# A change to a kernel

A Trainium2 kernel in raw Bass. Each change is traced through the code before it is run; then its result is given, and at the end why.

## The inputs

From the reference program:

~~~python
kernel_name = 'mk_vit_tower_cls_d1_tok_img1024_r4_1208ae'
~~~

The reference program's inputs, by name, type and shape:

~~~text
x: float32 [8, 64, 256, 4]
cls_tok: float32 [1, 1, 256]
L0_tok_Wq_w: float32 [64, 64]
L0_tok_Wq_b: float32 [64]
L0_tok_Wk_w: float32 [64, 64]
L0_tok_Wk_b: float32 [64]
L0_tok_Wv_w: float32 [64, 64]
L0_tok_Wv_b: float32 [64]
L0_tok_w_bias: float32 [256, 256]
L0_tok_out_w: float32 [256, 256]
L0_tok_out_b: float32 [256]
L0_tok_ln_g: float32 [256]
L0_tok_ln_b: float32 [256]
L0_tok_local_mask: bool [256, 256]
L0_attn_w_qkv: float32 [256, 3072]
L0_attn_reattn_w: float32 [16, 16]
L0_attn_ln_gamma: float32 [16]
L0_attn_ln_beta: float32 [16]
L0_attn_w_out: float32 [1024, 256]
L0_attn_b_out: float32 [256]
L0_ffn_w_gate: float32 [1024, 256]
L0_ffn_w_up: float32 [1024, 256]
L0_ffn_w_down: float32 [256, 1024]
~~~

## The kernel

This version passes the check below. Parts that the changes do not touch are left out, as marked.

~~~python
from contextlib import ExitStack
import concourse.bass as bass
from concourse import mybir
F32 = mybir.dt.float32
BF16 = mybir.dt.bfloat16
U8 = mybir.dt.uint8
U32 = mybir.dt.uint32
ALU = mybir.AluOpType
ACT = mybir.ActivationFunctionType
AX = mybir.AxisListType.X
P = 128
B = 8
T = 256
TT = T // P
M = 256
MC = M // P
# ... lines 17 to 19 left out
HP = H // 2
# ... lines 21 to 28 left out
NO = HP // 2
FI = 1024
# ... lines 31 to 35 left out
QMAX = 127.0
QEPS = 1e-5
# ... lines 38 to 53 left out
        self.sem, self.n = sem, len(steps)
        self.order = {s: i + 1 for i, s in enumerate(steps)}
        assert len(self.order) == self.n
    def at(self, b, step):
        return b * self.n + self.order[step]
    def before(self, b, step):
        return b * self.n + self.order[step] - 1
def is_(b, n):
    return isinstance(b, int) and b == n
def build(nc, t):
    with ExitStack() as ctx:
        def sb(name, shape, dt=F32):
            return ctx.enter_context(nc.sbuf_tensor(name, shape, dt))
        def sem(name):
            return ctx.enter_context(nc.semaphore(name))
        def stage(name, steps):
            return Stage(sem(name), steps)
# ... lines 71 to 91 left out
        w_gate = sb("w_gate", [P, MC, FI], BF16)
        w_up = sb("w_up", [P, MC, FI], BF16)
# ... lines 94 to 99 left out
        xt = sb("xt", [P, MC, T])
        xr = sb("xr", [P, TT, M])
        kv = sb("kv", [P, TT, MC, 2, P])
        th = sb("th", [P, MC, T])
# ... lines 104 to 132 left out
        sqb = sb("sqb", [P, 2, 1024])
# ... lines 134 to 138 left out
        an = sb("an", [P, TT, HP, AW, 2])
# ... lines 140 to 151 left out
        obias = sb("obias", [P, HP])
        ot = sb("ot", [P, HP, T + 1])
        otc = sb("otc", [P, HP, B])
# ... lines 155 to 159 left out
        rs_f = sb("rs_f", [P, TT])
        xf = xn
# ... lines 162 to 169 stand in the diff
        s2 = sb("s2", [P, TT])
        s2u = sb("s2u", [P, TT])
        cd = sb("cd", [P, TT])
# ... lines 173 to 176 left out
        big = [ctx.enter_context(nc.psum_tensor(f"big{i}", [P, 1024], F32)) for i in range(3)]
        small = ctx.enter_context(nc.psum_tensor("small", [P, 1024], F32))
        bank = [big[2][:, 0:512], big[2][:, 512:1024], small[:, 0:512], small[:, 512:1024]]
        projected = [big[2], small]
        def mix_place(n):
            return big[(n + 2) % 3]
# ... lines 183 to 189 stand in the diff
        s_w3 = sem("s_w3")
        s_xt = sem("s_xt")
        s_xr = sem("s_xr")
        s_sh = [[sem(f"s_sh{slot}{part}") for part in range(2)] for slot in range(2)]
# ... lines 194 to 204 stand in the diff
        setup_dve = stage("setup_dve", [
            "ones", "nh", "er", "ack", "hbq", "cst", "cag", "cve", "wb", "cn", "ct",
# ... lines 207 to 209 left out
        setup_act = stage("setup_act", ["ew", "qc"])
        setup_pe = stage("setup_pe", ["ct", "q", "k", "v", "z", "tot"])
        setup_pool = stage("setup_pool", ["crs"] + [(x, i) for i in range(3) for x in ("r", "w", "c")])
        pairs, grps, mixes = range(HP), range(NGRP), range(NMIX)
        pe_a = stage("pe_a", [("kv", 0), ("kv", 1), "q", "den", "num", "h", "xt"])
        act_a = stage("act_a", [("ek", 0), ("ek", 1), "tanh", "xt"])
        dve_a = stage("dve_a", [("kv", 0), ("kv", 1), "rd", "t", "y", "h1", ("st", 0), ("st", 1), ("ag", 0),
                                ("ag", 1), "ve", ("n", 0), ("n", 1), ("st2", 0), ("st2", 1), ("ag2", 0),
                                ("ag2", 1), "ve2", ("n2", 0), ("n2", 1)])
        pool_a = stage("pool_a", ["res", ("ekv", 0), ("ekv", 1), "rs", "g", "b", "rs2"])
        pool_h = stage("pool_h", ["hold"])
        pool_x = stage("pool_x", ["xnv"])
        pool_r = stage("pool_r", [x for n in mixes for x in [(y, n) for y in ("x", "yy", "w")]
                                  + (["qx", "qyy", "qw", "cyy", "cw"] if n == 4 else [])])
        pe_s = stage("pe_s", [("qk", 0), "class", ("s", 0), ("qk", 1)]
                     + [x for p in pairs[1:] for x in ([("qk", p + 1)] if p < HP - 1 else []) + [("s", p)]] + ["pt"])
        act_s = stage("act_s", [("q", 0)] + [x for p in pairs for x in
                      ([("q", p + 1)] if p < HP - 1 else []) + [("e", p)] + ([("eck", p // 2)] if p % 2 else [])
                      ] + ["eq"])
        finish = ["tot", "r", "pck", ("p", 0)]
        dve_s = stage("dve_s", ["sck", "sq", "mq", "nq"]
# ... lines 231 to 254 left out
        ff = ffn_stages("f", TT)
        fc = ffn_stages("fc", 1)
# ... lines 257 to 289 left out
        def _(sp):
            def load(b):
# ... lines 292 to 295 left out
                if not is_(b, 0):
                    sp.dma_start(xt[:], t["x_t"][b]).then_inc(s_xt, 16)
# ... lines 298 to 310 left out
            def store(b):
                for tt in range(TT):
                    sp.wait_ge(ff["dve"].sem, ff["dve"].at(b, ("o", tt)))
                    sp.dma_start(out_d[b, 1 + tt * P:1 + (tt + 1) * P, :], h3[:, tt, :]).then_inc(s_out, 16)
            def iteration(b, do_scores, do_mixer):
# ... lines 316 to 318 left out
                if do_mixer:
# ... lines 320 to 322 left out
            sp.dma_start(xt[:], t["x_t"][0]).then_inc(s_xt, 16)
# ... lines 324 to 337 left out
            sp.wait_ge(fc["dve"].sem, fc["dve"].at(0, ("o", 0)))
            sp.dma_start(out_d[:, 0, :], h3[0:B, 0, :]).then_inc(s_out, 16)
            sp.wait_ge(s_out, 16 * (B * TT + 1))
# ... lines 341 to 349 stand in the diff
                    last.then_inc(pe_a.sem, 1)
            def mixer_q(b):
                if not is_(b, 0):
                    pe.wait_ge(dve_s.sem, dve_s.at(b - 1, "pckt"))
                for c in range(MC):
                    last = mm(bank[2][:, c * T:(c + 1) * T], w_q_tok[:], xt[:, c, :], start=True, stop=True)
                last.then_inc(pe_a.sem, 1)
            def mixer_sums(b):
                pe.wait_ge(act_a.sem, act_a.at(b, ("ek", 1)))
                pe.wait_ge(dve_a.sem, dve_a.at(b, ("kv", 1)))
                if not is_(b, 0) and not is_(b, 1):
                    pe.wait_ge(act_o.sem, act_o.at(b - 2, ("o", 1, NO - 1)))
# ... lines 362 to 369 left out
            def mixer_out(b):
                pe.wait_ge(dve_a.sem, dve_a.at(b, "y"))
                pe.wait_ge(act_a.sem, act_a.at(b, "tanh"))
# ... lines 373 to 379 left out
            def mixer_turn(b):
                for tt in range(TT):
                    pe.wait_ge(dve_a.sem, dve_a.at(b, ("n2", tt)))
                    if tt == 0 and not is_(b, 0):
                        pe.wait_ge(dve_r.sem, dve_r.at(b - 1, "ca"))
                    for c in range(MC):
# ... lines 386 to 392 stand in the diff
                    pe.wait_ge(setup_dve.sem, setup_dve.at(0, "mean"))
                def class_scores():
                    if not is_(b, 0):
                        pe.wait_ge(dve_r.sem, dve_r.at(b - 1, ("a", NMIX - 3)))
                    for it in range(TT):
                        for c in range(MC):
                            mm(big[1][:, it * H:(it + 1) * H], xnt[:, c, it * P:(it + 1) * P],
                               u_q[:, c, :], start=(c == 0), stop=(c == MC - 1))
                    for c in range(MC):
                        last = mm(big[1][0:H, 64:64 + T], u_k[:, c, :], xnt[:, c, :],
                                  start=(c == 0), stop=(c == MC - 1))
                    last.then_inc(pe_s.sem, 1)
                def qk(p):
                    if p >= 2:
                        pe.wait_ge(act_s.sem, act_s.at(b, ("q", p - 2)))
                    elif p == 1:
                        if not is_(b, 0):
                            pe.wait_ge(dve_o.sem, dve_o.at(b - 1, ("h3", 0)))
                    elif not is_(b, 0):
# ... lines 412 to 418 left out
                def dots(p):
                    pe.wait_ge(act_s.sem, act_s.at(b, ("q", p)))
                    if p >= 2:
                        pe.wait_ge(act_s.sem, act_s.at(b, ("e", p - 2)))
                    elif p == 1:
                        pe.wait_ge(dve_s.sem, dve_s.at(b, "sq"))
                    elif not is_(b, 0):
                        pe.wait_ge(dve_r.sem, dve_r.at(b - 1, ("a", NMIX - 1)))
                    for it in range(TT):
                        for j in range(2):
                            last = mm(big[p % 2][:, (j * TT + it) * T:(j * TT + it + 1) * T],
# ... lines 430 to 435 left out
                if first_project:
                    first_project()
                dots(0)
                qk(1)
# ... lines 440 to 445 stand in the diff
                pe.wait_ge(dve_s.sem, dve_s.at(b, "sq"))
                for it in range(TT):
# ... lines 448 to 464 left out
            def mix_heads(b, n):
                it, jt, hf = group(n)
# ... lines 467 to 473 stand in the diff
                    pe.wait_ge(act_s.sem, act_s.at(b, ("e", HP - 1)))
                    if not is_(b, B - 1):
                        pe.wait_ge(dve_a.sem, dve_a.at(b + 1, "y"))
                    else:
                        pe.wait_ge(act_o.sem, act_o.at(b - 1, ("o", 1, NO - 1)))
# ... lines 479 to 483 left out
            def values(b, tt, hf):
                if (tt, hf) == (0, 0):
                    pe.wait_ge(pool_x.sem, pool_x.at(b, "xnv"))
                    if not is_(b, 0):
                        pe.wait_ge(ff["dve"].sem, ff["dve"].at(b - 1, ("o", 0)))
                elif (tt, hf) == (0, 1):
                    if not is_(b, 0):
                        pe.wait_ge(ff["dve"].sem, ff["dve"].at(b - 1, ("o", 1)))
                    else:
                        pe.wait_ge(act_v.sem, act_v.at(b, (0, 0)))
                elif (tt, hf) == (1, 0):
# ... lines 495 to 502 left out
            def attend(b, it, g):
                cols = slice(0, P + 2) if it == 0 else mixed(it)
                n = cols.stop - cols.start
                if g == 0:
                    pe.wait_ge(dve_r.sem, dve_r.at(b, "ca" if it == 0 else ("a", NMIX - 1)))
                    if it == 0:
                        if is_(b, 0):
                            pe.wait_ge(setup_dve.sem, setup_dve.at(0, "one_col"))
                        pe.wait_ge(act_v.sem, act_v.at(b, (1, 1)))
                if it == 1 and g == 1 and not is_(b, B - 1) and not is_(b, B - 2):
                    pe.wait_ge(dve_a.sem, dve_a.at(b + 2, ("kv", 0)))
                if it == 0 and g == 1 and not is_(b, B - 1):
                    pe.wait_ge(act_a.sem, act_a.at(b + 1, "xt"))
                if g >= 2:
                    pe.wait_ge(act_o.sem, act_o.at(b, ("o", it, g - 2)))
                for q in range(2):
                    for j in range(2):
                        h = 4 * g + 2 * q + j
                        for jt in range(TT):
                            last = mm(o_bank(it, g)[j * DH:(j + 1) * DH, q * T:q * T + n],
                                      v[:, jt, h * DH:(h + 1) * DH], an[:, jt, h // 2, cols, h % 2],
                                      start=(jt == 0), stop=(jt == TT - 1))
                last.then_inc(pe_o.sem, 1)
            def project(b, it):
                pe.wait_ge(act_o.sem, act_o.at(b, ("o", it, NO - 1)))
                if it == 1 and not is_(b, B - 1):
                    pe.wait_ge(dve_s.sem, dve_s.at(b + 1, "pckt"))
                    if not is_(b, B - 2):
                        pe.wait_ge(act_a.sem, act_a.at(b + 2, "tanh"))
                dst = bank[2][:, it * M:(it + 1) * M]
                for p in range(HP):
                    mm(dst, ot[:, p, in_ot(it)], w_out[:, p, :], start=(p == 0), stop=False)
# ... lines 535 to 558 stand in the diff
                                          w[:, c, hf * 512:(hf + 1) * 512], start=(c == 0), stop=(c == MC - 1))
                        last.then_inc(st["pe"].sem, 1)
                def turn_h(tt):
                    pe.wait_ge(st["dve"].sem, st["dve"].at(b, ("r2", tt)))
                    if tt and not is_(b, B - 1):
                        pe.wait_ge(act_v.sem, act_v.at(b + 1, (0, 0)))
                    elif tt:
                        pe.wait_ge(st["dve"].sem, st["dve"].at(b, ("o", tt - 1)))
                    elif st is fc:
                        pe.wait_ge(ff["dve"].sem, ff["dve"].at(B - 1, ("o", 1)))
                    for k in range(FK):
                        last = nc.tensor.transpose(bank3_bf[:, k * P:k * P + rows], hq[0:rows, k * P:(k + 1) * P],
                                                   ident_bf[0:rows, 0:rows])
                    last.then_inc(st["pe"].sem, 1)
                def down(tt):
                    pe.wait_ge(st["act"].sem, st["act"].at(b, ("ht", tt)))
                    for k in range(FK):
                        last = mm(bank[3][0:rows, 0:M], hqt[:, k, 0:rows], w_down[:, k, :],
                                  start=(k == 0), stop=(k == FK - 1))
                    last.then_inc(st["pe"].sem, 1)
                return turn_x, gate_up, turn_h, down
# ... lines 580 to 613 left out
            def iteration(b, do_scores, do_mixer):
                mix_heads(b, 3)
                if not is_(b, 0):
                    ffn(b - 1, ff, P, TT)[-1](1)
# ... lines 618 to 625 left out
                if do_scores:
                    mixer_turn(b + 1)
                attend(b, 0, 0)
# ... lines 629 to 647 stand in the diff
                project(b, 1)
                turn_h(0)
                if do_mixer:
                    mixer_out(b + 2)
                down(0)
                turn_x(1)
                gate_up(1)
                if do_scores:
                    begin_mixing(b + 1)
                turn_h(1)
                if not do_scores:
                    down(1)
            pe.wait_ge(s_w1, 16 * len(SETUP_MIXER))
            mixer_kv(0)
            mixer_q(0)
            setup_turn_class()
            mixer_sums(0)
            mixer_out(0)
            setup_class_qk()
# ... lines 667 to 675 stand in the diff
            begin_mixing(0)
            iteration(0, True, True)
# ... lines 678 to 685 left out
            turn_x, gate_up, turn_h, down = ffn(0, fc, B, 1)
            turn_x(0)
            gate_up(0)
            turn_h(0)
            down(0)
        @block.scalar
        def _(act):
            A = nc.scalar.activation
            def mixer_tanh(b):
# ... lines 695 to 699 left out
                A(th[:], bank[2][:, :].rearrange("p (c l) -> p c l", c=MC), ACT.Tanh, bias=half_bq[:, 0:1],
                  scale=0.5).then_inc(act_a.sem, 1)
            def mixer_exp(b):
                for st in range(TT):
                    act.wait_ge(dve_a.sem, dve_a.at(b, ("kv", st)))
                    A(kv[:, st, :, 0, :], kv[:, st, :, 0, :], ACT.Exp).then_inc(act_a.sem, 1)
            def mixer_turned(b):
                act.wait_ge(pe_a.sem, pe_a.at(b, "xt"))
                if not is_(b, 0):
                    act.wait_ge(pe_s.sem, pe_s.at(b - 1, ("s", HP - 1)))
# ... lines 710 to 712 left out
            def scores(b, before_last=None):
                def q(p):
                    act.wait_ge(pe_s.sem, pe_s.at(b, ("qk", p)))
                    A(qk_t[:, p % 2, :, :], projected[p % 2][:, :].rearrange("p (w l) -> p w l", w=2)[:, :, 0:T],
                      ACT.Copy).then_inc(act_s.sem, 1)
                q(0)
                for p in pairs:
                    g = p // 2
                    if p < HP - 1:
                        q(p + 1)
                    elif before_last:
                        before_last()
                    act.wait_ge(dve_s.sem, dve_s.at(b, ("nb", p)))
                    if not (is_(b, 0) and g < 2):
                        act.wait_ge(s_sh[g % 2][p % 2], 16 * 2 * (b * 2 + g // 2))
                    for j in range(2):
                        for it in range(TT):
                            h = 2 * p + j
                            last = A(pst[:, g % 2, h % GH, it, :],
                                     big[p % 2][:, (j * TT + it) * T:(j * TT + it + 1) * T], ACT.Exp,
                                     bias=nb[:, h, it:it + 1], scale=SCALE, accum_out=sums[:, h, it:it + 1])
                    last.then_inc(act_s.sem, 1)
                    if p % 2:
                        act.wait_ge(dve_s.sem, dve_s.at(b, ("d", g)))
                        hs = slice(g * GH, (g + 1) * GH)
                        A(eck[:, hs, :], dck[:, hs, :], ACT.Exp).then_inc(act_s.sem, 1)
                act.wait_ge(dve_s.sem, dve_s.at(b, "nq"))
                if not is_(b, 0):
                    act.wait_ge(pe_r.sem, pe_r.at(b - 1, "ca"))
                A(pq[:], sqc[:], ACT.Exp, bias=nq[:, 0:1], scale=SCALE, accum_out=sumq[:, 0:1]).then_inc(act_s.sem, 1)
            def square(b, n):
# ... lines 744 to 746 left out
                if n < 2 and not is_(b, 0):
                    act.wait_ge(ff["dve"].sem, ff["dve"].at(b - 1, ("r2", n)))
                A(sqb[:, n % 2, :], mix_place(n)[:, :], ACT.Square, scale=0.5).then_inc(act_r.sem, 1)
            def root(b, n):
# ... lines 751 to 753 left out
                A(y0[:, n % 2, :], var[:, n % 2, :], ACT.Ln, bias=eps_re[:, 0:1]).then_inc(act_r.sem, 1)
                act.wait_ge(act_r.sem, act_r.at(b, ("ln", n)))
                A(y0[:, n % 2, :], y0[:, n % 2, :], ACT.Exp, scale=-0.5).then_inc(act_r.sem, 1)
            def begin_mixing(b):
# ... lines 758 to 763 left out
                A(s257, bank[2][0:H, 64:64 + T + 1], ACT.Square, scale=0.5).then_inc(act_r.sem, 1)
                square(b, 1)
            def mix(b, do_scores):
                for n in mixes[1:]:
# ... lines 768 to 774 left out
                    elif n == 3:
                        act.wait_ge(pe_r.sem, pe_r.at(b, "cv"))
                        A(cvar, bank[3][0:H, 0:T + 1], ACT.Identity, bias=eps_re[0:H, 0:1]).then_inc(act_r.sem, 1)
                        A(cln, bank[3][0:H, 0:T + 1], ACT.Ln, bias=eps_re[0:H, 0:1]).then_inc(act_r.sem, 1)
                        act.wait_ge(act_r.sem, act_r.at(b, "cln"))
                        A(cln, cln, ACT.Exp, scale=-0.5).then_inc(act_r.sem, 1)
                        act.wait_ge(dve_r.sem, dve_r.at(b, "qv"))
                        A(qln[:], qvar[:], ACT.Ln, bias=eps_re[:, 0:1]).then_inc(act_r.sem, 1)
                        act.wait_ge(act_r.sem, act_r.at(b, "qln"))
                        A(qy0[:], qln[:], ACT.Exp, scale=-0.5).then_inc(act_r.sem, 1)
# ... lines 785 to 788 left out
                    elif n == 6:
                        attend(b, 0, 0)
                for g in range(1, NO):
                    attend(b, 0, g)
            def attend(b, it, g):
                act.wait_ge(pe_o.sem, pe_o.at(b, ("o", it, g)))
                if g == 0 and not is_(b, 0):
                    act.wait_ge(pool_o.sem, pool_o.at(b - 1, "oc"))
                    act.wait_ge(pe_o.sem, pe_o.at(b - 1, ("out", it)))
                if it == 0:
                    for q in range(2):
                        p = 2 * g + q
                        last = A(obias[:, p:p + 1], o_bank(it, g)[:, q * T + ONE:q * T + ONE + 1], ACT.Copy,
                                 scale=beta[:, p:p + 1])
                    last.then_inc(act_o.sem, 1)
                    act.wait_ge(act_o.sem, act_o.at(b, ("ob", g)))
                dst = slice(0, P + 1) if it == 0 else in_ot(it)
                n = dst.stop - dst.start
                for q in range(2):
                    p = 2 * g + q
                    last = A(ot[:, p, dst], o_bank(it, g)[:, q * T:q * T + n], ACT.Identity, bias=obias[:, p:p + 1],
                             scale=gamma[:, p:p + 1])
                last.then_inc(act_o.sem, 1)
            def values(b, tt, hf):
                if (tt, hf) == (0, 0) and not is_(b, 0):
                    act.wait_ge(pe_o.sem, pe_o.at(b - 1, ("o", 1, NO - 1)))
                act.wait_ge(pe_v.sem, pe_v.at(b, (tt, hf)))
# ... lines 816 to 828 stand in the diff
                if tt:
                    act.wait_ge(st["pe"].sem, st["pe"].at(b, ("dn", tt - 1)))
                A(hqt[:, :, 0:rows], bank3_bf[:, 0:FK * P].rearrange("p (k l) -> p k l", k=FK)[:, :, 0:rows],
                  ACT.Copy).then_inc(st["act"].sem, 1)
            def iteration(b, do_scores, do_mixer):
                mix(b, do_scores)
                if do_scores:
# ... lines 836 to 852 stand in the diff
            for dst, src in SETUP_ACT:
                act.dma_start(dst, src).then_inc(s_w2, 16)
# ... lines 855 to 857 left out
            A(ew_t[:], ew_t[:], ACT.Exp).then_inc(setup_act.sem, 1)
# ... lines 859 to 861 left out
            A(v[:, 0, :], big[0][:, :], ACT.Copy).then_inc(setup_act.sem, 1)
            mixer_turned(0)
            scores(0)
# ... lines 865 to 868 left out
            for b in range(1, B - 2):
                iteration(b, True, True)
# ... lines 871 to 877 stand in the diff
            V = nc.vector
            def norm_stats(b, st, src, rows, tiles, stats, mv, ve, names):
                s, a, e = names
                c, r = slice(tiles[0], tiles[-1] + 1), slice(0, rows)
                for tt in tiles:
                    V.bn_stats(stats[r, tt, :], src[r, tt, :]).then_inc(st.sem, 1)
                dve.wait_ge(st.sem, st.at(b, (s, tiles[-1])))
                V.memset(ve[r, c], 0.0)
                for tt in tiles:
                    V.bn_aggr(mv[r, tt, :], stats[r, tt, :]).then_inc(st.sem, 1)
                dve.wait_ge(st.sem, st.at(b, (a, tiles[-1])))
                V.tensor_scalar(ve[r, c], mv[r, c, 1], EPS_LN, None, ALU.add).then_inc(st.sem, 1)
            def norm_apply(b, st, src, dst, rows, tiles, mv, rs, pool_st, pool_step):
                dve.wait_ge(pool_st.sem, pool_st.at(b, pool_step))
                r = slice(0, rows)
                for tt in tiles:
                    V.tensor_scalar(dst[r, tt, :], src[r, tt, :], mv[r, tt, 0:1], rs[r, tt:tt + 1],
                                    ALU.subtract, ALU.mult).then_inc(st.sem, 1)
            def mixer_in(b):
                if not is_(b, 0):
                    dve.wait_ge(pe_a.sem, pe_a.at(b - 1, "num"))
                for st in range(TT):
                    dve.wait_ge(pe_a.sem, pe_a.at(b, ("kv", st)))
                    V.tensor_tensor(kv[:, st, :, :, :].rearrange("p c a d -> p c (a d)"),
                                    bank[st][:, :].rearrange("p (c x) -> p c x", c=MC),
                                    b_kv[:, :].unsqueeze(1).to_broadcast([P, MC, 2 * P]), ALU.add)\
                        .then_inc(dve_a.sem, 1)
            def mixer_y(b):
                th_f, yt_f = th[:].rearrange("p c l -> p (c l)"), yt[:].rearrange("p c l -> p (c l)")
# ... lines 907 to 911 left out
                dve.wait_ge(act_a.sem, act_a.at(b, "tanh"))
                V.scalar_tensor_tensor(out=th_f, in0=th_f, scalar=1.0, in1=yt_f, op0=ALU.add, op1=ALU.mult)\
# ... lines 914 to 918 left out
            def mixer_out(b):
# ... lines 920 to 923 left out
                V.tensor_tensor(h2[:].rearrange("p t m -> p (t m)"), bank[2][:, :],
                                xr[:].rearrange("p t m -> p (t m)"), ALU.add).then_inc(dve_a.sem, 1)
                dve.wait_ge(dve_a.sem, dve_a.at(b, "h1"))
                norm_stats(b, dve_a, h2, P, range(TT), st_a, mv_a, ve_a, ("st", "ag", "ve"))
            def mixer_first_norm(b):
                norm_apply(b, dve_a, h2, h2, P, range(TT), mv_a, rs_a, pool_a, "rs")
            def mixer_stats(b):
                dve.wait_ge(pool_a.sem, pool_a.at(b, "b"))
# ... lines 932 to 938 stand in the diff
                    .then_inc(dve_s.sem, 1)
                V.tensor_copy(sqc[:, 0:T], big[1][0:H, 64:64 + T]).then_inc(dve_s.sem, 1)
# ... lines 941 to 944 left out
                if first:
                    first()
                def finish_group(g):
                    hs = slice(g * GH, (g + 1) * GH)
                    dve.wait_ge(act_s.sem, act_s.at(b, ("eck", g)))
                    V.tensor_tensor(tot[:, hs, :], sums[:, hs, :], eck[:, hs, :], ALU.add).then_inc(dve_s.sem, 1)
# ... lines 951 to 965 left out
                for p in pairs:
                    hs = slice(2 * p, 2 * p + 2)
                    dve.wait_ge(pe_s.sem, pe_s.at(b, ("s", p)))
                    V.reduce_max(mx[:, hs, :], big[p % 2][:, :].rearrange("p (h t l) -> p h t l", h=2, t=TT), AX)\
# ... lines 970 to 973 left out
                    if p % 2:
                        g = slice(p // 2 * GH, (p // 2 + 1) * GH)
# ... lines 976 to 981 stand in the diff
                        finish_group(p // 2 - 1)
                    if p in between:
                        between[p]()
                finish_group(NGRP - 1)
                normalise(NGRP - 1, 1)
                dve.wait_ge(act_s.sem, act_s.at(b, "eq"))
# ... lines 988 to 993 left out
            def variance(b, n):
                dve.wait_ge(act_r.sem, act_r.at(b, ("sq", n)))
                V.reduce_sum(var[:, n % 2, :], sqb[:, n % 2, :].rearrange("p (c g) -> p c g", g=H), AX)\
                    .then_inc(dve_r.sem, 1)
            def mix(b, do_scores):
                def class_parts():
                    dve.wait_ge(pool_r.sem, pool_r.at(b, "cw"))
                    V.scalar_tensor_tensor(out=qrs[:], in0=qw[:], scalar=-3.0, in1=qy0[:], op0=ALU.add, op1=ALU.mult)\
                        .then_inc(dve_r.sem, 1)
                    V.scalar_tensor_tensor(out=cw, in0=cw, scalar=-3.0, in1=cln, op0=ALU.add, op1=ALU.mult)\
# ... lines 1004 to 1007 left out
                    V.tensor_tensor(an[:, :, :, CQ, :], bank[2][:, 0:TT * H].rearrange("p (t a b) -> p t a b", t=TT, b=2),
                                    qrs[:].unsqueeze(2).unsqueeze(3).to_broadcast([P, TT, HP, 2]), ALU.mult)\
                        .then_inc(dve_r.sem, 1)
                    V.tensor_tensor(ack[0:H, :], bank[2][0:H, 64:64 + T + 1], cw, ALU.mult).then_inc(dve_r.sem, 1)
                for n in mixes:
# ... lines 1013 to 1021 left out
                    V.scalar_tensor_tensor(out=rstd[:, n % 2, :], in0=nww[:, n % 2, :], scalar=-3.0, in1=y0[:, n % 2, :],
                                           op0=ALU.add, op1=ALU.mult).then_inc(dve_r.sem, 1)
# ... lines 1024 to 1044 left out
            def project(b, it):
                dve.wait_ge(pe_o.sem, pe_o.at(b, ("out", it)))
                if it == 0:
                    dve.wait_ge(pool_h.sem, pool_h.at(b, "hold"))
                    if not is_(b, 0):
                        dve.wait_ge(s_out, 16 * TT * b)
                V.tensor_tensor(h3[:, it, :], bank[2][:, it * M:(it + 1) * M], hold[:, it, :], ALU.add)\
                    .then_inc(dve_o.sem, 1)
            def ffn_stats(b, st, rows, tt, before):
                dve.wait_ge(*before)
                norm_stats(b, st["dve"], h3, rows, [tt], st_f, mv_f, ve_f, ("st", "ag", "ve"))
            def ffn_norm(b, st, rows, tt):
                s, r, c = st["dve"], slice(0, rows), slice(tt, tt + 1)
                if st is ff and tt == 0 and not is_(b, B - 1):
                    dve.wait_ge(pe_a.sem, pe_a.at(b + 1, "xt"))
                norm_apply(b, s, h3, xf, rows, [tt], mv_f, rs_f, st["pool"], ("rs", tt))
                dve.wait_ge(s.sem, s.at(b, ("n", tt)))
                V.tensor_reduce(am[r, c], xf[r, tt, :], AX, ALU.max, apply_absolute_value=True).then_inc(s.sem, 1)
                dve.wait_ge(s.sem, s.at(b, ("am", tt)))
                V.tensor_scalar(am[r, c], am[r, c], QEPS, 1.0 / QMAX, ALU.max, ALU.mult).then_inc(s.sem, 1)
                dve.wait_ge(s.sem, s.at(b, ("amc", tt)))
                V.reciprocal(sx[r, c], am[r, c]).then_inc(s.sem, 1)
            def ffn_quant(b, st, rows, tt):
                s, r, c = st["dve"], slice(0, rows), slice(tt, tt + 1)
                dve.wait_ge(s.sem, s.at(b, ("sx", tt)))
                if not is_(b, 0):
                    dve.wait_ge(st["pe"].sem, st["pe"].at(b - 1, ("xt", tt)))
                V.tensor_scalar(xf[r, tt, :], xf[r, tt, :], sx[r, c], ROUND, ALU.mult, ALU.add)\
                    .then_inc(s.sem, 1)
# ... lines 1074 to 1084 stand in the diff
                ffn_quant(b, st, rows, tt)
                if after:
                    after()
            def ffn_h(b, st, rows, tt, between=None, after_hh=None, after_ah=None):
                s, r, c = st["dve"], slice(0, rows), slice(tt, tt + 1)
# ... lines 1090 to 1099 stand in the diff
                    after_hh()
                dve.wait_ge(s.sem, s.at(b, ("hh", tt)))
                V.tensor_reduce(ah[r, c], w, AX, ALU.max, apply_absolute_value=True).then_inc(s.sem, 1)
# ... lines 1103 to 1113 stand in the diff
                V.tensor_scalar(w, w, s2u[r, c], ROUND, ALU.mult, ALU.add).then_inc(s.sem, 1)
                dve.wait_ge(s.sem, s.at(b, ("r1", tt)))
                if tt:
                    dve.wait_ge(st["pe"].sem, st["pe"].at(b, ("ht", tt - 1)))
                V.tensor_scalar(hq[r, :], w, ROUND, None, ALU.subtract).then_inc(s.sem, 1)
            def ffn_out(b, st, rows, tt):
                s, r = st["dve"], slice(0, rows)
                dve.wait_ge(st["pe"].sem, st["pe"].at(b, ("dn", tt)))
                V.scalar_tensor_tensor(out=h3[r, tt, :], in0=bank[3][r, 0:M], scalar=cd[r, tt:tt + 1],
                                       in1=h3[r, tt, :], op0=ALU.mult, op1=ALU.add).then_inc(s.sem, 1)
            def iteration(b, do_scores, do_mixer):
                mix(b, do_scores)
                h3_0 = dve_o.sem, dve_o.at(b, ("h3", 0))
                if do_scores:
# ... lines 1128 to 1141 stand in the diff
                ffn_x(b, ff, P, 1, (dve_o.sem, dve_o.at(b, ("h3", 1))), lambda: ffn_out(b, ff, P, 0))
                if do_mixer:
                    mixer_out(b + 2)
                ffn_h(b, ff, P, 1, None, (lambda: mixer_first_norm(b + 2)) if do_mixer else None,
                      (lambda: variance(b + 1, 0)) if do_scores else None)
                if not do_scores:
                    ffn_out(b, ff, P, 1)
# ... lines 1149 to 1163 left out
            then(V.tensor_scalar(ve_f[:, 0:1], mv_f[:, 0, 1:2], EPS_LN, None, ALU.add))
# ... lines 1165 to 1168 left out
            mixer_in(0)
# ... lines 1170 to 1206 left out
            then(V.tensor_tensor(prod, v[:, 0, :], big[1][:, :], ALU.mult))
# ... lines 1208 to 1215 left out
            then(V.tensor_tensor(v_gamma, bank[3][:, 0:HP], gamma[:], ALU.mult))
            then(V.tensor_tensor(vbt[:, :, H], bank[3][:, 0:HP], beta[:], ALU.mult))
            done("vg")
            then(V.tensor_tensor(vbt[:, :, 0:H], sel, v_gamma.unsqueeze(2).to_broadcast([P, HP, H]), ALU.mult))
            dve.wait_ge(s_w3, 16 * len(SETUP_FFN))
            for i in range(3):
                then(V.tensor_reduce(w_mean[:, i:i + 1], raw[i], mybir.AxisListType.XY, ALU.add,
# ... lines 1223 to 1225 left out
            then(V.tensor_scalar(w_mean[:], bank[3][:, M:M + 3], 1.0 / (FI * M), None, ALU.mult))
            done("mean")
# ... lines 1228 to 1235 stand in the diff
            variance(0, 0)
            iteration(0, True, True)
# ... lines 1238 to 1243 left out
            V.tensor_tensor(h3[0:B, 0, :], bank[2][0:B, 0:M], cls_row[0:B, :], ALU.add).then_inc(dve_c.sem, 1)
            ffn_x(0, fc, B, 0, (dve_c.sem, dve_c.at(0, "h3")))
            ffn_h(0, fc, B, 0)
            ffn_out(0, fc, B, 0)
        @block.gpsimd
        def _(pool):
# ... lines 1250 to 1255 left out
            def power(b, st, src, ve, rs, rows, c, step):
                pool.wait_ge(src.sem, src.at(b, step))
                G.tensor_tensor(rs[0:rows, c], ve[0:rows, c], neg_half[0:rows, c], ALU.pow).then_inc(st.sem, 1)
            def residual(b):
# ... lines 1260 to 1262 left out
                G.tensor_tensor(xr[:], xr[:], tok_out_b[:].unsqueeze(1).to_broadcast([P, TT, M]), ALU.add)\
# ... lines 1264 to 1279 left out
            def copy_xn(b):
                pool.wait_ge(act_a.sem, act_a.at(b, "xt"))
# ... lines 1282 to 1295 left out
            def newton_class(b):
                pool.wait_ge(dve_r.sem, dve_r.at(b, "qv"))
                G.tensor_tensor(qx[:], qvar[:], eps_re[:, 0:1].to_broadcast([P, TT]), ALU.add).then_inc(pool_r.sem, 1)
# ... lines 1299 to 1317 left out
            def class_columns(b):
                pool.wait_ge(act_o.sem, act_o.at(b, ("o", 0, NO - 1)))
# ... lines 1320 to 1352 left out
            for i, w in enumerate((w_gate, w_up, w_down)):
# ... lines 1354 to 1356 left out
                G.tensor_scalar(raw[i], raw[i], -ROUND, 1.0, ALU.add, ALU.mult).then_inc(setup_pool.sem, 1)
# ... lines 1358 to 1420 left out
~~~

## The check

Each version is built for the chip and then run in the instruction-level simulator with its race detector on. The run must end, and the outputs must be finite and agree with the reference within bounds. A version can fail by a data race, a semaphore race, a deadlock, NaN or inf, wrong values, a read of memory that it has not written, or a refusal by the build. The simulator fills memory that was never written with NaN and refuses most reads of bytes that still belong to an earlier tile. The race detector takes semaphore waits and drains, with what follows from them, as order. Queue order serves between TensorE's matmuls and transposes, except in the row-tile case below; on another engine it does not order a compute instruction's write after an earlier compute instruction's read, whatever the distance. It also counts as data races, when nothing orders them, two engines on one PSUM bank and 32-partition quadrant, reads included; two matmuls from different row tiles of one tiling mode into one bank and quadrant; and two Pool instructions in which different Q7 cores both read or both write the same 16 partitions, the cores being counted from each operand's start partition. A wait on an engine's compute instruction covers its earlier compute instructions. Most reads of SBUF or PSUM bytes last written under another tensor's name are refused, padding included.

## Change 1, to the kernel above

~~~diff
--- before.py
+++ after.py
@@ -162,8 +162,6 @@
         am = sb("am", [P, TT])
         sx = sb("sx", [P, TT])
         cg = sb("cg", [P, TT])
-        cg_half = sb("cg_half", [P, TT])
-        cgu = sb("cgu", [P, TT])
         ah = sb("ah", [P, TT])
         hm = sb("hm", [P, TT])
         cu = sb("cu", [P, TT])
@@ -183,7 +181,10 @@
         def o_bank(it, g):
             return bank[(3, 2)[g % 2] if it == 0 else (3, 0)[g % 2]]
         bank3_bf = bank[3].bitcast(BF16)
+        bank2_bf = bank[2].bitcast(BF16)
         big0_bf = big[0][:, :].bitcast(BF16)
+        def turned_x(ahead):
+            return bank2_bf[:, T * 2:T * 2 + MC * P] if ahead else big0_bf[:, 0:MC * P]
         s_w1 = sem("s_w1")
         s_w = sem("s_w")
         s_w2 = sem("s_w2")
@@ -194,11 +195,11 @@
         s_out = sem("s_out")
         def ffn_stages(tag, tiles):
             each = range(tiles)
-            x_part = ["st", "ag", "ve", "n", "am", "amc", "sx", "q1", "q2", "cg", "cgh", "cu", "cgu"]
-            h_part = ["t", "hh", "ah", "th", "s2", "s2u", "cd", "r1", "r2"]
+            x_part = ["st", "ag", "ve", "n", "am", "amc", "sx", "q1", "q2", "cg", "cu"]
+            h_part = ["hh", "ah", "th", "s2", "s2u", "cd", "r1", "r2"]
             return dict(
                 pe=stage(f"pe_{tag}", [(x, tt) for tt in each for x in ("xt", "g", "gu", "ht", "dn")]),
-                act=stage(f"act_{tag}", [(x, tt) for tt in each for x in ("xt", "tanh", "ht")]),
+                act=stage(f"act_{tag}", [(x, tt) for tt in each for x in ("xt", "silu", "ht")]),
                 dve=stage(f"dve_{tag}", [(x, 0) for x in x_part + h_part] + [(x, tt) for tt in each[1:] for x in x_part]
                           + [("o", 0)] + [(x, tt) for tt in each[1:] for x in h_part + ["o"]]),
                 pool=stage(f"pool_{tag}", [("rs", tt) for tt in each]))
@@ -341,9 +342,9 @@
         @block.tensor
         def _(pe):
             mm = nc.tensor.matmul
-            def mixer_kv(b):
+            def mixer_kv(b, tiles=range(TT)):
                 pe.wait_ge(s_xt, 16 * (b + 1))
-                for st in range(TT):
+                for st in tiles:
                     for c in range(MC):
                         last = mm(bank[st][:, c * T:(c + 1) * T], xt[:, c, st * P:(st + 1) * P], w_kv_tok[:],
                                   start=True, stop=True)
@@ -386,7 +387,7 @@
                         last = nc.tensor.transpose(bank[2][:, c * T + tt * P:c * T + (tt + 1) * P],
                                                    xn[:, tt, c * P:(c + 1) * P], ident[:])
                 last.then_inc(pe_a.sem, 1)
-            def scores(b, first_project=None):
+            def scores(b, first_project=None, before_last=None):
                 pe.wait_ge(act_a.sem, act_a.at(b, "xt"))
                 if is_(b, 0):
                     pe.wait_ge(dve_a.sem, dve_a.at(b, "h1"))
@@ -440,6 +441,8 @@
                 for p in pairs[1:]:
                     if p < HP - 1:
                         qk(p + 1)
+                    elif before_last:
+                        before_last()
                     dots(p)
             def turn_class(b):
                 pe.wait_ge(dve_s.sem, dve_s.at(b, ("pck", NGRP - 1)))
@@ -467,7 +470,10 @@
                 if n >= 3:
                     pe.wait_ge(dve_r.sem, dve_r.at(b, ("a", n - 3)))
                 elif n and not is_(b, 0):
-                    pe.wait_ge(ff["dve"].sem, ff["dve"].at(b - 1, (("t", "hh")[n - 1], 1)))
+                    if n == 1:
+                        pe.wait_ge(ff["act"].sem, ff["act"].at(b - 1, ("silu", 1)))
+                    else:
+                        pe.wait_ge(ff["dve"].sem, ff["dve"].at(b - 1, ("hh", 1)))
                 elif n == 0:
                     for s in s_sh[0] + s_sh[1]:
                         pe.wait_ge(s, 16 * 2 * (NGRP // 2) * (b + 1))
@@ -535,24 +541,24 @@
                 mm(dst, ack[:, it * P:(it + 1) * P], z_cls[:], start=False, stop=True).then_inc(pe_o.sem, 1)
             def ffn(b, st, rows, tiles):
                 def turn_x(tt):
+                    ahead = st is ff and tt == 0 and not is_(b, B - 1)
                     if tt:
                         pe.wait_ge(st["dve"].sem, st["dve"].at(b, ("hh", tt - 1)))
                     elif st is fc:
                         pe.wait_ge(ff["dve"].sem, ff["dve"].at(B - 1, ("hh", 1)))
-                    elif not is_(b, B - 1):
-                        pe.wait_ge(act_s.sem, act_s.at(b + 1, ("e", HP - 2)))
                     pe.wait_ge(st["dve"].sem, st["dve"].at(b, ("q2", tt)))
                     for c in range(MC):
-                        last = nc.tensor.transpose(big0_bf[:, c * P:c * P + rows],
+                        last = nc.tensor.transpose(turned_x(ahead)[:, c * P:c * P + rows],
                                                    xq[0:rows, tt, c * P:(c + 1) * P], ident_bf[0:rows, 0:rows])
                     last.then_inc(st["pe"].sem, 1)
-                def gate_up(tt):
+                def gate_up(tt, parts=(0, 1)):
                     pe.wait_ge(st["act"].sem, st["act"].at(b, ("xt", tt)))
                     if st is ff and tt == 0 and is_(b, 0):
                         pe.wait_ge(setup_pool.sem, setup_pool.at(0, ("c", 2)))
-                    for k, w in enumerate((w_gate, w_up)):
-                        if k and st is ff and tt == 0 and not is_(b, B - 1):
-                            pe.wait_ge(act_s.sem, act_s.at(b + 1, ("e", HP - 1)))
+                    for k in parts:
+                        w = (w_gate, w_up)[k]
+                        if st is ff and tt == 0 and not is_(b, B - 1):
+                            pe.wait_ge(act_s.sem, act_s.at(b + 1, ("e", HP - 2 + k)))
                         for hf in range(2):
                             for c in range(MC):
                                 last = mm(big[k][0:rows, hf * 512:(hf + 1) * 512], xqt[:, c, tt * P:tt * P + rows],
@@ -629,19 +635,22 @@
                 attend(b, 0, 1)
                 attend(b, 0, 2)
                 attend(b, 0, 3)
+                turn_x, gate_up, turn_h, down = ffn(b, ff, P, TT)
                 if do_scores:
-                    scores(b + 1, lambda: project(b, 0))
+                    scores(b + 1, lambda: project(b, 0), (lambda: mixer_kv(b + 2, [0])) if do_mixer else None)
                 else:
                     project(b, 0)
-                turn_x, gate_up, turn_h, down = ffn(b, ff, P, TT)
                 turn_x(0)
-                gate_up(0)
+                if do_mixer:
+                    mixer_kv(b + 2, [1])
+                attend(b, 1, 0)
+                gate_up(0, [0])
+                attend(b, 1, 1)
+                gate_up(0, [1])
                 if do_scores:
                     turn_class(b + 1)
-                if do_mixer:
-                    mixer_kv(b + 2)
-                for g in range(NO):
-                    attend(b, 1, g)
+                attend(b, 1, 2)
+                attend(b, 1, 3)
                 if do_mixer:
                     mixer_q(b + 2)
                     mixer_sums(b + 2)
@@ -667,9 +676,9 @@
             mixer_turn(0)
             setup_class_value()
             setup_totals()
-            scores(0)
+            scores(0, None, lambda: mixer_kv(1, [0]))
+            mixer_kv(1, [1])
             turn_class(0)
-            mixer_kv(1)
             mixer_q(1)
             mixer_sums(1)
             mixer_out(1)
@@ -816,13 +825,16 @@
                 A(v[:, tt, hf * 512:(hf + 1) * 512], bank[3][:, :], ACT.Copy).then_inc(act_v.sem, 1)
             def ffn_x(b, st, rows, tt):
                 act.wait_ge(st["pe"].sem, st["pe"].at(b, ("xt", tt)))
+                ahead = st is ff and tt == 0 and not is_(b, B - 1)
                 A(xqt[:, :, tt * P:tt * P + rows],
-                  big0_bf[:, 0:MC * P].rearrange("p (c l) -> p c l", c=MC)[:, :, 0:rows],
+                  turned_x(ahead).rearrange("p (c l) -> p c l", c=MC)[:, :, 0:rows],
                   ACT.Copy).then_inc(st["act"].sem, 1)
-            def ffn_tanh(b, st, rows, tt):
+            def ffn_silu(b, st, rows, tt):
+                if tt == 0:
+                    nc.scalar.preload_act_table_set("silu_and_others")
                 act.wait_ge(st["pe"].sem, st["pe"].at(b, ("g", tt)))
-                act.wait_ge(st["dve"].sem, st["dve"].at(b, ("cgh", tt)))
-                A(sqb[0:rows, tt, :], big[0][0:rows, :], ACT.Tanh, scale=cg_half[0:rows, tt:tt + 1])\
+                act.wait_ge(st["dve"].sem, st["dve"].at(b, ("cg", tt)))
+                A(sqb[0:rows, tt, :], big[0][0:rows, :], ACT.Silu, scale=cg[0:rows, tt:tt + 1])\
                     .then_inc(st["act"].sem, 1)
             def ffn_h(b, st, rows, tt):
                 act.wait_ge(st["pe"].sem, st["pe"].at(b, ("ht", tt)))
@@ -836,17 +848,16 @@
                     scores(b + 1, lambda: ffn_x(b, ff, P, 0))
                 else:
                     ffn_x(b, ff, P, 0)
-                ffn_tanh(b, ff, P, 0)
-                attend(b, 1, 0)
                 if do_mixer:
                     mixer_exp(b + 2)
-                for g in range(1, NO):
+                ffn_silu(b, ff, P, 0)
+                for g in range(NO):
                     attend(b, 1, g)
                 if do_mixer:
                     mixer_tanh(b + 2)
                 ffn_h(b, ff, P, 0)
                 ffn_x(b, ff, P, 1)
-                ffn_tanh(b, ff, P, 1)
+                ffn_silu(b, ff, P, 1)
                 if do_scores:
                     begin_mixing(b + 1)
                 ffn_h(b, ff, P, 1)
@@ -871,7 +882,7 @@
             iteration(B - 2, True, False)
             iteration(B - 1, False, False)
             ffn_x(0, fc, B, 0)
-            ffn_tanh(0, fc, B, 0)
+            ffn_silu(0, fc, B, 0)
             ffn_h(0, fc, B, 0)
         @block.vector
         def _(dve):
@@ -932,7 +943,7 @@
                 norm_stats(b, dve_a, h2, P, range(TT), st_a, mv_a, ve_a, ("st2", "ag2", "ve2"))
             def mixer_norm(b):
                 norm_apply(b, dve_a, h2, xn, P, range(TT), mv_a, rs_a, pool_a, "rs2")
-            def scores(b, first=None, between={}):
+            def scores(b, first=None, between={}, after_last=None):
                 dve.wait_ge(pe_s.sem, pe_s.at(b, "class"))
                 V.tensor_scalar(nsck[:].rearrange("p h t -> p t h"),
                                 big[1][:, 0:TT * H].rearrange("p (t h) -> p t h", t=TT), -SCALE, None, ALU.mult)\
@@ -976,6 +987,8 @@
                         dve.wait_ge(dve_s.sem, dve_s.at(b, ("nb", p)))
                         V.tensor_tensor(dck[:, g, :], nb[:, g, :], nsck[:, g, :], ALU.subtract)\
                             .then_inc(dve_s.sem, 1)
+                        if p == HP - 1 and after_last:
+                            after_last()
                         if p > 2:
                             normalise(p // 2 - 1, 1)
                     elif p:
@@ -1074,11 +1087,7 @@
                 dve.wait_ge(s.sem, s.at(b, ("q1", tt)))
                 V.tensor_scalar(xq[r, tt, :], xf[r, tt, :], ROUND, None, ALU.subtract).then_inc(s.sem, 1)
                 V.tensor_tensor(cg[r, c], am[r, c], w_mean[r, 0:1], ALU.mult).then_inc(s.sem, 1)
-                dve.wait_ge(s.sem, s.at(b, ("cg", tt)))
-                V.tensor_scalar(cg_half[r, c], cg[r, c], 0.5, None, ALU.mult).then_inc(s.sem, 1)
                 V.tensor_tensor(cu[r, c], am[r, c], w_mean[r, 1:2], ALU.mult).then_inc(s.sem, 1)
-                dve.wait_ge(s.sem, s.at(b, ("cu", tt)))
-                V.tensor_tensor(cgu[r, c], cg_half[r, c], cu[r, c], ALU.mult).then_inc(s.sem, 1)
             def ffn_x(b, st, rows, tt, before, after=None):
                 ffn_stats(b, st, rows, tt, before)
                 ffn_norm(b, st, rows, tt)
@@ -1090,10 +1099,7 @@
                 w = sqb[r, tt, :]
                 if between:
                     between()
-                dve.wait_ge(st["act"].sem, st["act"].at(b, ("tanh", tt)))
-                V.scalar_tensor_tensor(out=w, in0=w, scalar=1.0, in1=big[0][r, :], op0=ALU.add, op1=ALU.mult)\
-                    .then_inc(s.sem, 1)
-                dve.wait_ge(s.sem, s.at(b, ("t", tt)))
+                dve.wait_ge(st["act"].sem, st["act"].at(b, ("silu", tt)))
                 dve.wait_ge(st["pe"].sem, st["pe"].at(b, ("gu", tt)))
                 V.tensor_tensor(w, big[1][r, :], w, ALU.mult).then_inc(s.sem, 1)
                 if after_hh:
@@ -1103,11 +1109,11 @@
                 if after_ah:
                     after_ah()
                 dve.wait_ge(s.sem, s.at(b, ("ah", tt)))
-                V.tensor_scalar(hm[r, c], ah[r, c], cgu[r, c], QEPS, ALU.mult, ALU.max).then_inc(s.sem, 1)
+                V.tensor_scalar(hm[r, c], ah[r, c], cu[r, c], QEPS, ALU.mult, ALU.max).then_inc(s.sem, 1)
                 dve.wait_ge(s.sem, s.at(b, ("th", tt)))
                 V.reciprocal(s2[r, c], hm[r, c]).then_inc(s.sem, 1)
                 dve.wait_ge(s.sem, s.at(b, ("s2", tt)))
-                V.tensor_scalar(s2u[r, c], s2[r, c], QMAX, cgu[r, c], ALU.mult, ALU.mult).then_inc(s.sem, 1)
+                V.tensor_scalar(s2u[r, c], s2[r, c], QMAX, cu[r, c], ALU.mult, ALU.mult).then_inc(s.sem, 1)
                 V.tensor_scalar(cd[r, c], hm[r, c], 1.0 / QMAX, w_mean[r, 2:3], ALU.mult, ALU.mult)\
                     .then_inc(s.sem, 1)
                 dve.wait_ge(s.sem, s.at(b, ("s2u", tt)))
@@ -1128,14 +1134,12 @@
                     def first():
                         project(b, 0)
                         ffn_stats(b, ff, P, 0, h3_0)
-                    scores(b + 1, first, {0: lambda: ffn_norm(b, ff, P, 0), 1: lambda: ffn_quant(b, ff, P, 0)})
+                    scores(b + 1, first, {0: lambda: ffn_norm(b, ff, P, 0), 1: lambda: ffn_quant(b, ff, P, 0)},
+                           (lambda: mixer_in(b + 2)) if do_mixer else None)
                 else:
                     project(b, 0)
                     ffn_x(b, ff, P, 0, h3_0)
-                if do_mixer:
-                    ffn_h(b, ff, P, 0, lambda: mixer_in(b + 2))
-                else:
-                    ffn_h(b, ff, P, 0)
+                ffn_h(b, ff, P, 0)
                 if do_mixer:
                     mixer_y(b + 2)
                 project(b, 1)
@@ -1228,8 +1232,7 @@
             then(V.tensor_scalar(w_mean[:], w_mean[:], QEPS, None, ALU.max))
             done("meanc")
             then(V.reciprocal(w_scale, w_mean[:]))
-            scores(0)
-            mixer_in(1)
+            scores(0, None, {}, lambda: mixer_in(1))
             mixer_y(1)
             mixer_out(1)
             mixer_first_norm(1)
~~~

### Trace

1. The hunks, in order.
 - SBUF: `cg_half` and `cgu` go.
 - PSUM names: `bank2_bf` and `turned_x(ahead)`.
 - Stage lists: "cgh", "cgu" and "t" go; "tanh" becomes "silu".
 - PE: `mixer_kv` takes tiles; `scores` takes `before_last`; `mix_heads` n=1 waits on ACT "silu".
 - `turn_x` may target bank[2] and drops its e(HP-2) wait; `gate_up` is split by part.
 - PE iteration and setup are reordered.
 - ACT: `ffn_x` source, Silu with `cg`, a table preload, `mixer_exp` moved earlier.
 - DVE: `mixer_in` runs inside `scores`; products use `cu`; `ffn_h` loses a multiply.

2. Stage counts. The DVE x part issues st, ag, ve, n, am, amc, sx, q1, q2, cg, cu: 11 increments for 11 names. The h part issues hh, ah, hm ("th"), s2, s2u, cd, r1, r2: 8 for 8. Tile 1's x part precedes ("o",0), as `ffn_x(..., 1, ..., ffn_out(0))` issues it. The counts agree.

3. Arithmetic. Formerly w = (1+tanh(cg·g/2))·g·u, scaled by cg·cu/2. Now w = silu(cg·g)·u, scaled by cu. Since silu(x) = x(1+tanh(x/2))/2, the products are equal. `hm`, `s2u` and `cd` follow consistently.

4. Does `hm` read `cu` before it lands? Its DVE wait is ("ah",tt), a count after "cu" on the same stage; it covers the write. Is `cg` overwritten while ACT reads it? DVE waits ("silu",tt) in `ffn_h` before the next batch's `cg`. For fc, `cg[0:8,0]` is written after DVE has waited on silu of batch 7. Next-batch `cu` writes follow the r1 wait on s2u, which covers the last read.

5. `sqb` before Silu: variance on DVE read it earlier. The ACT wait ("cg",tt) names a later DVE instruction, so that read is ordered. `tensor_tensor(w, big[1], w)` has one PSUM input, which is legal. It waits for silu and gu.

6. Geometry of `turned_x(True)`. T=256, so bf16 columns 512:768 of bank[2], fp32 columns 256:384, 512 bytes. It stays inside `small`'s first 2 KiB bank and under the same tensor. For g 0..3, NO=4, so HP=8 and H=16.

7. Is bank[2] free when PE transposes? project(b,0) wrote 0:256; DVE h3(0) read it, and qk(1) waits for h3. The last prior user is qk(7) in `small`, read by ACT q(7); `dots(7)` waits ("q",7) before turn_x(0). The removed e(6) wait protected big[0], which this write no longer touches. `gate_up(0,[0])` waits e(6), and part 1 waits e(7), through HP-2+k. For b=B-1, `ahead` is false on both engines and big[0] is used as before.

8. Who next writes bank[2] after ACT's copy? gate_up(0,[0]) waits ("xt",0) on ACT, and it precedes turn_class, mixer_q and project(b,1) on PE. The copy has ended by then. No bank conflict arises with attend(b,1,0), which writes bank[3]; q(7)'s read of that bank was covered by dots(7).

9. mixer_kv(b+2,[0]) writes bank[0], half of big[2]. Its last reader is ACT q(6), and dots(6) waited ("q",6). Since q(6) read both halves, tile [1] in bank[1] is also safe. The groups use start=True and are complete, so bit clearing harms no open group.

10. attend(b,1,1) writes bank[0]. It waits dve_a (b+2,("kv",0)), supplied by `mixer_in` in `after_last`. That needs pe_a kv0 and kv1, both issued before attend(b,1,0), so there is no circle. For b=6 no mixer runs, and q(6)'s read was covered already. bank[1] is next used by the sums, which wait ("kv",1).

11. Circle around the last pair. ACT: q(7), e(6), ffn_x waits turn_x(0), then e(7). PE: kv[0], dots(7) waiting q(7) and e(5), turn_x(0) waiting q2, produced by DVE at p=1. No PE step before turn_x needs e(7). DVE at p=7 waits s(7), writes nb and dck, then waits kv1; PE reaches kv1 after turn_x without DVE progress. e(7) has its nb and eck(3) its d(3) before `after_last`.

12. Continuing: gate_up(0,[1]) waits e(7). turn_class needs DVE pck(3), which needs eck(3). ACT then does mixer_exp with kv ready, silu with g ready, and attend(1,0). PE attend(1,2) waits o(1,0), which follows. It closes. DVE's ffn_h(0) waits silu and gu, both reachable.

13. Does kv[0] before dots(7) depend on something later? It waits s_xt ≥ 16(b+3). SP's position of load(b+2) against the score shuffles is in lines left out, as is load(1) in setup. If the shuffles came first there would be a cycle through e(7). The printed lines do not show this. xt itself is free since mixer_q(b+1).

14. kv in SBUF: `mixer_in` waits pe_a (b+1,"num") before overwriting. dve_a steps of b+1 through n2 precede mixer_turn(b+1), which PE ran before these scores, so the count order holds. In setup, kv(1,[0]) and kv(1,[1]) meet `mixer_in(1)` the same way.

15. turn_class now follows attend(b,1,0) and (b,1,1). Its destination is left out. The pckt waits guard bank[2] in mixer_q and project, while the old attends wrote bank[3] and bank[0] with no pckt wait, so bank[2] fits.

16. `mix_heads` n=1 writes big[0]. The last reader is now silu(b-1,1), and it waits exactly that. ACT issues that Silu before `begin_mixing`. n=2 writes big[1] and waits hh. turn_x(1) into big[0] waits hh(0), which followed silu(0).

17. Silu is among the functions that the Trainium skill's ScalarE page lists; the preload only names a set. The Trainium skill does not say whether that builder call exists.

18. Weighing. The riskiest new access is turn_x(0) into bank[2]; `pe.wait_ge(act_s.sem, act_s.at(b, ("q", p)))` at p=7 closes it. The residue is the unseen load order and the preload call. The forecast is a pass.

Verdict before the run: it passes the check (chance of passing: 80 in 100).

### Result

The version passed the check. It also gave the right result on a Trainium2 chip.

## Why change 1 passed

A near version failed with a data race:

~~~text
PsumBankConflict: PSUM bank conflict (core 0): Activation READ(small) and the earlier PE WRITE(small) both use PSUM bank 6, partitions 0-31, and nothing orders them: the earlier instruction is PE instruction #337 and engine Activation is only synchronized with PE instructions through #331.
Prior Instruction I-776 :  PE Matmult out=[dt.bfloat16@small_set+640:[[2048, 128], [1, 128]]] in=[dt.bfloat16@ident_bf_set:[[128, 128], [1, 128]], dt.bfloat16@xq_set+128:[[512, 128], [1, 128]]] start_tensor_calc=True stop_tensor_calc=True is_transpose=True tile_size=(128, 128) tile_position=(0, 0)  update:S[pe_f]++1
[cut]
~~~

From that version to this one:

~~~diff
--- before.py
+++ after.py
@@ -637,15 +637,11 @@
                 attend(b, 0, 3)
                 turn_x, gate_up, turn_h, down = ffn(b, ff, P, TT)
-                def before_last():
-                    turn_x(0)
-                    if do_mixer:
-                        mixer_kv(b + 2, [0])
                 if do_scores:
-                    scores(b + 1, lambda: project(b, 0), before_last)
-                    if do_mixer:
-                        mixer_kv(b + 2, [1])
+                    scores(b + 1, lambda: project(b, 0), (lambda: mixer_kv(b + 2, [0])) if do_mixer else None)
                 else:
                     project(b, 0)
-                    turn_x(0)
+                turn_x(0)
+                if do_mixer:
+                    mixer_kv(b + 2, [1])
                 attend(b, 1, 0)
                 gate_up(0, [0])
~~~

The riskiest place is `turn_x(0)`, whose transposes now land in `bank2_bf[:, T * 2:T * 2 + MC * P]`, fp32 columns 256:384 of `small`. ACT's `q(7)` reads `projected[1]`, also `small`, in columns 0:256 and 512:768. The bytes are disjoint, but the first half is the same bank. The Trainium skill's PSUM page and the check both count two engines on one bank and quadrant as a conflict, whatever the columns.

In this version `turn_x(0)` follows `scores`. There `dots(7)` has already executed `pe.wait_ge(act_s.sem, act_s.at(b, ("q", p)))`, so the read has ended. Later writers of that bank come after `gate_up`, which waits for ACT's ("xt",0) copy.

The near version called `turn_x(0)` in `before_last`, ahead of `dots(7)`. Only the q(6) wait had passed, and `q(7)` itself waits just for ("qk", 7), issued earlier. The message fits: the PE write is a transpose at `small_set+640`, which is the c=1 block (512+128), PE instruction #337, while ACT is synchronized only through #331. The part of the message shown does not print the reading instruction, but the count names it: the two transposes are #336 and #337, the four matmuls of `dots(6)` are #332 to #335, so #331 is the last of `qk(7)`, the one that `q(7)` waits for. Moving the call behind `dots(7)` removed the conflict. The chip result was right for this version; no chip run of the near version is shown, but the skill page calls such collisions a real hardware error.

The trace in hindsight. The forecast was right. Step 7 decided it, by naming `q(7)` as the last reader of `small` and the wait in `dots(7)` that precedes `turn_x(0)`. Step 13 rested on left-out SP lines and step 15 on a left-out destination ("so bank[2] fits" is inferred). Step 17 left open whether `preload_act_table_set` exists. The pass settles that the build accepts the call, that the load order makes no cycle, and that the moved `turn_class` causes no reported race; the chip run also gave right values with Silu.

To carry over. When a PE write is moved into a PSUM bank that another engine still reads, check that the wait for that reader comes before the write in PE's program order, even where the columns are disjoint.
